# A change to a kernel

A Trainium2 kernel in raw Bass. Each change is traced through the code before it is run; then its result is given, and at the end why.

## The inputs

From the reference program:

~~~python
kernel_name = 'mk_xattn_ffn_d1_seqx_r4_0f6ec2'
~~~

The reference program's inputs, by name, type and shape:

~~~text
x: float32 [16, 256, 256]
ctx_1024: float32 [16, 256, 256]
L0_ffn_w_gate: float32 [704, 256]
L0_ffn_w_up: float32 [704, 256]
L0_ffn_w_down: float32 [256, 704]
~~~

## The kernel

This version passes the check below. Parts that the changes do not touch are left out, as marked.

~~~python
import concourse.bass as bass
from concourse import mybir
from contextlib import ExitStack
fp32 = mybir.dt.float32
bf16 = mybir.dt.bfloat16
int32 = mybir.dt.int32
ALU = mybir.AluOpType
ACT = mybir.ActivationFunctionType
AX = mybir.AxisListType
B, S, D = 16, 256, 256
H, DK = 16, 16
QT = S // 128
FI = 704
BLK = 16
TILES = B * QT
NT = 6
FH = FI // 2
HG = 4
NG = H // HG
EPS = 1e-5
PROD = 6 * DK
MAGIC, ONE, UP, TINY = 2.0 ** 22, 1 + 2.0 ** -21, 1 + 2.0 ** -23, 1e-12
WCOLS = 3 * NT * D
WS = WCOLS // B
LOTS = 8 + NT
ROWS = PROD + 2
RING = 4
CONSTS = 8
AHEAD = 24
LEAD = 3
class Step:
    def __init__(self, first, count, period, i=None):
        self.first, self.count, self.period, self.i = first, count, period, i
    def item(self, off):
        t = self.first + off
        return t if self.i is None else self.i * self.period + t
    def times(self, off, per, more=0):
        t = max(per * (self.first + off) + more, 0)
        return t if self.i is None else self.i * (self.period * per) + t
    def turn(self, off, ring, per=1):
        t = per * ((self.first + off) // ring + 1)
        return t if self.i is None else self.i * (self.period // ring * per) + t
    def slot(self, off, ring):
        return (self.first + off) % ring
    def has(self, off):
        return 0 <= self.first + off < self.count
# ... lines 47 to 54 left out
def attention_steps(eng, body, start=1):
    steps(eng, body, -LEAD, start, (B - LEAD - 1) // RING, RING, B - 1, B)
def ffn_steps(eng, body):
    steps(eng, body, 0, 5, (TILES - 8) // 2, 2, TILES + 3, TILES)
def program(nc, x, ctx_in, wg_in, wu_in, wd_in, out):
# ... lines 60 to 62 left out
    es = ExitStack()
    with es:
        def sb(name, shape, dt=fp32):
            return es.enter_context(nc.sbuf_tensor(name, shape, dt))
        def pb(name, shape, dt=fp32):
            return es.enter_context(nc.psum_tensor(name, shape, dt))
        def sem(name):
            return es.enter_context(nc.semaphore(name))
        X1 = sb("X1", [128, TILES * D])
        W = sb("W", [128, WCOLS])
        WN = [W[:, m * NT * D:(m + 1) * NT * D].rearrange("p (r c) -> p r c", c=D) for m in range(2)]
        WD = W[:, 2 * NT * D:].rearrange("p (r c) -> p r c", r=2)
        WC = sb("WC", [128, WS])
        wmax, winv = sb("wmax", [128, WS // BLK]), sb("winv", [128, WS // BLK])
        wscale = [sb(f"wscale{r}", [128, WS // BLK]) for r in range(2)]
        ident, identb = sb("ident", [128, 128]), sb("identb", [128, 128], bf16)
        below = sb("below", [128, 1])
        mhalf, ones = sb("mhalf", [128, QT]), sb("ones", [128, (ROWS - PROD) * H * S // 128], bf16)
        C = [sb(f"C{r}", [128, QT, D]) for r in range(RING)]
        QN = sb("QN", [128, QT, 2, DK, H // 2])
        REST = sb("REST", [128, QT, 2, DK, H // 2])
        KB = [sb(f"KB{r}", [128, 3, QT, 2, DK, H // 2], bf16) for r in range(2)]
        QB = [sb(f"QB{r}", [128, 3, QT, 2, DK, H // 2], bf16) for r in range(2)]
        KP = [sb(f"KP{r}", [128, 3, 512], bf16) for r in range(2)]
        QP = [sb(f"QP{r}", [128, 3, 512], bf16) for r in range(2)]
        KS = [sb(f"KS{r}", [128, H, S], bf16) for r in range(RING)]
        QS = [sb(f"QS{r}", [128, H, S], bf16) for r in range(RING)]
        VA = [sb(f"VA{r}", [128, QT, H, 32]) for r in range(2)]
        P = [sb(f"P{r}", [128, HG, QT, S]) for r in range(2)]
        OT = [sb(f"OT{r}", [128, NG, S]) for r in range(2)]
        stats = sb("stats", [128, QT, 6])
        mv = sb("mv", [128, QT, 2])
        ve = [sb(f"ve{r}", [128, QT]) for r in range(2)]
        rstd = [sb(f"rstd{r}", [128, QT]) for r in range(2)]
        MF = [sb(f"MF{r}", [128, QT, H]) for r in range(2)]
        MP = [sb(f"MP{r}", [128, QT, 2, H], bf16) for r in range(2)]
        MT = [sb(f"MT{r}", [2 * H, S], bf16) for r in range(2)]
        rden = sb("rden", [128, H])
        onrm = [sb(f"onrm{q}", [128, H, DK]) for q in range(QT)]
        fstats, fmv = sb("fstats", [128, 6]), [sb(f"fmv{r}", [128, 2]) for r in range(2)]
        fve = [sb(f"fve{r}", [128, 1]) for r in range(2)]
        frstd = [sb(f"frstd{r}", [128, 1]) for r in range(2)]
        xmax, xscale, xinv = ([sb(f"{n}{r}", [128, D // BLK]) for r in range(2)] for n in ("xmax", "xscale", "xinv"))
        hmax, hscale, hinv = ([sb(f"{n}{r}", [128, FI // BLK]) for r in range(2)] for n in ("hmax", "hscale", "hinv"))
        def carve(stack, *widths):
            words, at, carved = stack[:, :, :].rearrange("p h t -> p (h t)").bitcast(fp32), 0, []
            for w in widths:
                carved.append(words[:, at:at + w])
                at += w
            return carved
        WTR = [carve(z, 2 * FI)[0].rearrange("p (k c) -> p k c", k=2) for z in (KS[0], QS[0])]
        WDT = carve(KS[1], NT * D)[0].rearrange("p (k c) -> p k c", c=D)
        XN0, XN1, XC0, XC1, XQ0, XQ1, XT0, XT1 = carve(QS[1], *[D] * 8)
        XN = [XN0, XN1]
        XC = [XC0, XC1]
        XQ = [XQ0, XQ1]
        XT = [z.rearrange("p (k c) -> p k c", k=2) for z in (XT0, XT1)]
        (HN0, HC0, SG0), (HN1, HC1, SG1) = (carve(z, FI, FI, FH) for z in (KS[2], QS[2]))
        HN = [HN0, HN1]
        HC = [HC0, HC1]
        SG = [SG0, SG1]
        (HQ0, HQ1, OB0), (HT0, HT1, OB1) = (carve(z, NT * 128, NT * 128, D) for z in (KS[3], QS[3]))
        HQ = [HQ0, HQ1]
        HT = [z.rearrange("p (k c) -> p k c", k=NT) for z in (HT0, HT1)]
        OB = [OB0, OB1]
        SC = [pb(f"SC{r}", [128, QT, S]) for r in range(3)]
        MX = [pb(f"MX{r}", [128, QT, S]) for r in range(2)]
        PV = pb("PV", [128, 2, S])
        T = pb("T", [128, 2, 512])
        TA, TB = T[:, 0, :], T[:, 1, :]
        TA16, TB16 = TA.bitcast(bf16), TB.bitcast(bf16)
        GP = [MX[0][:, :, :].rearrange("p q s -> p (q s)")[:, 0:FH], SC[0][:, :, :].rearrange("p q s -> p (q s)")[:, 0:FH]]
        UPP = [PV[:, :, :].rearrange("p q s -> p (q s)")[:, 0:FH], SC[1][:, :, :].rearrange("p q s -> p (q s)")[:, 0:FH]]
        DP = SC[2][:, 0, :]
        XP = MX[1][:, 0, :].rearrange("p (k c) -> p k c", k=2)
        HP = T[:, :, :].rearrange("p a (b c) -> p (a b) c", c=128)[:, 0:NT, :]
# ... lines 139 to 141 left out
        consts = sem("consts")
# ... lines 143 to 150 left out
        sc_ready, exp_done = sem("sc_ready"), sem("exp_done")
        pv_done, pv_out = sem("pv_done"), sem("pv_out")
        o_den, o_norm, x1_ready = sem("o_den"), sem("o_norm"), sem("x1_ready")
        w_zeroed, w_loaded = sem("w_zeroed"), sem("w_loaded")
        w_seq, w_scaled, w_abs, w_c, w_grid, w_done = (sem(n) for n in
            ("w_seq", "w_scaled", "w_abs", "w_c", "w_grid", "w_done"))
        ones_ready, ones_out = sem("ones_ready"), sem("ones_out")
        w_tr, w_out = sem("w_tr"), sem("w_out")
        zeroed = sem("zeroed")
        h_abs, x_abs = sem("h_abs"), sem("x_abs")
        f_seq, fve_ready, frstd_ready = sem("f_seq"), sem("fve_ready"), sem("frstd_ready")
        x_seq, xc_ready, x_pool, xq_ready = sem("x_seq"), sem("xc_ready"), sem("x_pool"), sem("xq_ready")
        xp_ready, xt_ready, gu_ready, silu_done, h_done = (sem(n) for n in
            ("xp_ready", "xt_ready", "gu_ready", "silu_done", "h_done"))
        h_seq, hc_ready, h_pool, hq_ready = sem("h_seq"), sem("hc_ready"), sem("h_pool"), sem("hq_ready")
        hp_ready, ht_ready, down_ready, out_ready = (sem(n) for n in ("hp_ready", "ht_ready", "down_ready", "out_ready"))
        stored = [sem(f"stored{r}") for r in range(2)]
        passed = sem("passed")
        block = es.enter_context(nc.Block())
        def tiles(b):
            return bass.ds(b * (QT * D), QT * D)
        def gate(eng):
            eng.sem_inc(passed, 1)
        def by_parity(cols):
            return cols.rearrange("p (a e d) -> p e d a", e=2, d=DK)
        def tile(t):
            return X1[:, bass.ds(t * D, D)]
        def blocks(z):
            return z.rearrange("p (b k) -> p b k", k=BLK)
        def each(z):
            return z.unsqueeze(2).to_broadcast([128, z.shape[1], BLK])
        lots = []
        for m in range(2):
            for k in range(2):
                for a in range(2):
                    rs = range(3 * a, 3 * a + 3)
                    lots.append((WTR[m][:, k, 384 * a:min(FI, 384 * a + 384)],
                                 [WN[m][0:min(128, FI - 128 * r), r, 128 * k:128 * (k + 1)] for r in rs]))
        for c in range(NT):
            lots.append((WDT[:, c, :], [WD[:, r, 128 * c:128 * (c + 1)] for r in range(2)]))
        def w_bank(n):
            return MX[n % 2][:, :, :].rearrange("p q s -> p (q s)")
        def wslice(st, off):
            return W[:, bass.ds(st.item(off) * WS, WS)]
        @block.sync
        def _(sp):
            def load(b, r):
                sp.dma_start(X1[:, tiles(b)].rearrange("p (q c) -> p q c", q=QT),
                             x_d[:, bass.ds(b * QT, QT), :]).then_inc(loaded[r], 16)
                sp.dma_start(C[r][:, :, :], c_d[:, bass.ds(b * QT, QT), :]).then_inc(loaded[r], 16)
            def stack(dst, parts, order, r):
                for j, p in enumerate(order):
                    sp.dma_start(dst[DK * j:DK * (j + 1), :, :].rearrange("d h t -> d (h t)"),
                                 parts[:, p, :]).then_inc(stacked[r], 16)
            load(0, 0)
            sp.wait_ge(ones_ready, 1)
            for r in range(RING):
                sp.dma_start(KS[r][PROD:ROWS, :, :].rearrange("d h t -> d (h t)"), ones[:, :]).then_inc(ones_out, 16)
            load(1, 1)
            sp.wait_ge(w_zeroed, 4)
            for m, w in enumerate((wg_in, wu_in)):
                full = FI // 128
                sp.dma_start(WN[m][:, 0:full, :], w[0:full * 128, :].rearrange("(r p) c -> p r c", p=128)
                             ).then_inc(w_loaded, 16)
                sp.dma_start(WN[m][0:FI - full * 128, full, :], w[full * 128:FI, :]).then_inc(w_loaded, 16)
            sp.dma_start(WD[:, :, 0:FI], wd_in.rearrange("(r p) c -> p r c", p=128)).then_inc(w_loaded, 16)
            for b in range(2, RING):
                load(b, b)
            def attention_step(st):
                if st.first >= 0 and st.has(RING):
                    sp.wait_ge(v_ready, st.times(0, 1, 1))
                    gate(sp)
                    load(st.item(RING), st.slot(RING, RING))
                if st.has(LEAD):
                    r = st.slot(LEAD, RING)
                    sp.wait_ge(k_out, st.times(LEAD, 3, 3))
                    gate(sp)
                    sp.wait_ge(sc_ready, st.times(0, H, 1))
                    gate(sp)
                    stack(KS[r], KP[st.slot(LEAD, 2)], (0, 1, 2, 0, 1, 0), r)
                if st.has(1):
                    sp.wait_ge(mt_ready, st.times(1, 1, 1))
                    gate(sp)
                    r = st.slot(1, 2)
                    sp.dma_start(QS[st.slot(1, RING)][PROD:ROWS, :, :].rearrange("d h t -> d (h t)"),
                                 MT[r][:, :]).then_inc(m_stacked[r], 16)
                if st.has(LEAD):
                    sp.wait_ge(q_out, st.times(LEAD, 3, 3))
                    gate(sp)
                    stack(QS[r_q(st)], QP[st.slot(LEAD, 2)], (0, 0, 0, 1, 1, 2), r_q(st))
            def r_q(st):
                return st.slot(LEAD, RING)
            def ffn_step(st):
                if st.has(-3):
                    r = st.slot(-3, 2)
                    sp.wait_ge(out_ready, st.times(-3, 1, 1))
                    gate(sp)
                    sp.dma_start(o_d[:, bass.ds(st.item(-3), 1), :].rearrange("p a c -> p (a c)"),
                                 OB[r][:, :]).then_inc(stored[r], 16)
# ... lines 250 to 259 left out
        def _(pool):
# ... lines 261 to 344 left out
            def grid(z, c, sem_, wait_sem, st, off):
                pool.wait_ge(wait_sem, st.times(off, 1, 1))
                nc.gpsimd.tensor_tensor(z, z, c, ALU.add).then_inc(sem_, 1)
                pool.wait_ge(sem_, st.times(off, 2, 1))
                nc.gpsimd.tensor_tensor(z, z, c, ALU.subtract).then_inc(sem_, 1)
            def ffn_step(st):
                if st.has(-1) and st.first < TILES:
                    r = st.slot(-1, 2)
                    grid(HN[r][:, :], HC[r][:, :], h_pool, hc_ready, st, -1)
                if st.has(2):
                    r = st.slot(2, 2)
                    grid(XN[r][:, :], XC[r][:, :], x_pool, xc_ready, st, 2)
                    pool.wait_ge(x_pool, st.times(2, 2, 2))
                    pool.wait_ge(xp_ready, st.times(1, 1))
                    nc.gpsimd.tensor_tensor(blocks(XQ[r][:, :]), blocks(XN[r][:, :]), each(xscale[r][:, :]),
                                            ALU.mult).then_inc(xq_ready, 1)
                if st.has(3):
                    r = st.slot(3, 2)
                    pool.wait_ge(fve_ready, st.times(3, 1, 1))
                    nc.gpsimd.tensor_tensor(frstd[r][:, :], fve[r][:, :], mhalf[:, 0:1], ALU.pow).then_inc(frstd_ready, 1)
# ... lines 365 to 371 left out
            for r in range(2):
                nc.gpsimd.memset(HQ[r][:, FI:], 0.0).then_inc(zeroed, 1)
            ffn_steps(pool, ffn_step)
        @block.scalar
        def _(act):
            def part_out(parts, n, tr, out_sem, st):
                rs = st.slot(LEAD - 2, RING)
                act.wait_ge(tr, st.times(LEAD, 2, 1 + n // 2))
                if n == 0 and st.first + LEAD >= 2:
                    act.wait_ge(stacked[rs], st.turn(LEAD - 2, RING, 192))
                nc.scalar.activation(parts[:, n, :], (TA16[:, 0:512], TA16[:, 512:], TB16[:, 0:512])[n],
                                     ACT.Copy).then_inc(out_sem, 1)
            def exp(st, g, j):
                if not st.has(0):
                    return
                h = HG * g + j
                act.wait_ge(sc_ready, st.times(0, H, h + 2))
                if j == 0:
                    act.wait_ge(pv_done, st.times(0, NG, g - 1))
                nc.scalar.activation(P[g % 2][:, j, :, :], SC[h % 3][:, :, :], ACT.Exp,
                                     scale=0.25).then_inc(exp_done, 1)
            def evacuate(st, off, half):
                r = st.slot(off, 2)
                act.wait_ge(pv_done, st.times(off, NG, 2 * half + 2))
                if half == 0:
                    act.wait_ge(o_tr, st.times(off - 1, 2, 1))
                nc.scalar.activation(OT[r][:, 2 * half:2 * half + 2, :], PV[:, :, :], ACT.Copy).then_inc(pv_out, 1)
            def attention_step(st):
                for g in range(NG):
                    for j in range(HG):
                        exp(st, g, j)
                        if (g, j) == (0, 1) and st.has(LEAD - 1):
                            act.wait_ge(w_scaled, st.times(LEAD - 1, 1, 1))
                            act.wait_ge(w_grid, st.times(LEAD - 1, 2))
                            nc.scalar.activation(WC[:, :], wslice(st, LEAD - 1), ACT.Abs, scale=MAGIC).then_inc(w_abs, 1)
                        if (g, j) == (1, 0) and st.has(LEAD):
                            part_out(KP[st.slot(LEAD, 2)], 0, k_tr, k_out, st)
                        if (g, j) == (1, 2) and st.has(LEAD):
                            part_out(KP[st.slot(LEAD, 2)], 1, k_tr, k_out, st)
                        if (g, j) == (1, 0) and st.has(LEAD):
                            part_out(KP[st.slot(LEAD, 2)], 2, k_tr, k_out, st)
                        if (g, j) == (0, 2) and st.has(-1):
                            evacuate(st, -1, 1)
                        if (g, j) == (2, 3) and st.has(0):
                            evacuate(st, 0, 0)
                        if (g, j) == (3, 1) and st.has(LEAD):
                            part_out(QP[st.slot(LEAD, 2)], 0, q_tr, q_out, st)
                        if (g, j) == (3, 3) and st.has(LEAD):
                            part_out(QP[st.slot(LEAD, 2)], 1, q_tr, q_out, st)
                        if (g, j) == (3, 3) and st.has(LEAD):
                            part_out(QP[st.slot(LEAD, 2)], 2, q_tr, q_out, st)
            def silu(st, a):
                act.wait_ge(gu_ready, st.times(0, 4, 2 * a + 1))
                act.wait_ge(h_done, st.times(-1, 2, a + 1))
                nc.scalar.activation(SG[a][:, :], GP[a], ACT.Silu).then_inc(silu_done, 1)
            def ffn_step(st):
                if st.has(0):
                    silu(st, 0)
                if st.has(-1) and st.first < TILES:
                    r = st.slot(-1, 2)
                    act.wait_ge(h_abs, st.times(-1, 2, 1))
                    nc.scalar.activation(HC[r][:, :], HC[r][:, :], ACT.Relu, bias=below[:, :]).then_inc(h_abs, 1)
                    act.wait_ge(h_abs, st.times(-1, 2, 2))
                    nc.scalar.activation(HC[r][:, :], HC[r][:, :], ACT.Copy, bias=MAGIC * ONE).then_inc(hc_ready, 1)
                if st.has(-2):
                    r = st.slot(-2, 2)
                    act.wait_ge(hp_ready, st.times(-2, 1, 1))
                    act.wait_ge(down_ready, st.times(-3, 1))
                    nc.scalar.activation(HT[r][:, :, :], HP, ACT.Copy).then_inc(ht_ready, 1)
                if st.has(1):
                    r = st.slot(1, 2)
                    act.wait_ge(xp_ready, st.times(1, 1, 1))
                    act.wait_ge(gu_ready, st.times(0, 4))
                    nc.scalar.activation(XT[r][:, :, :], XP, ACT.Copy).then_inc(xt_ready, 1)
                if st.has(2):
                    r = st.slot(2, 2)
                    act.wait_ge(x_seq, st.times(2, 6, 6))
                    nc.scalar.activation(XC[r][:, :], XN[r][:, :], ACT.Abs, scale=MAGIC).then_inc(x_abs, 1)
                if st.has(0):
                    silu(st, 1)
                    r = st.slot(0, 2)
                    act.wait_ge(h_seq, st.times(0, 5, 5))
                    nc.scalar.activation(HC[r][:, :], HN[r][:, :], ACT.Abs, scale=MAGIC).then_inc(h_abs, 1)
            attention_steps(act, attention_step)
            for t in (-3, -2):
                ffn_step(Step(t, TILES, 2))
            attention_step(Step(B - 1, B, RING))
            attention_step(Step(B, B, RING))
            ffn_step(Step(-1, TILES, 2))
            ffn_steps(act, ffn_step)
        @block.vector
        def _(dve):
            nc.vector.memset(ones[:, :], 1.0).then_inc(ones_ready, 1)
            def maximum(st, g, j):
                off, h = divmod(HG * g + j + AHEAD, H)
                if not st.has(off):
                    return
                dve.wait_ge(mx_ready, st.times(off, H, h + 1))
                nc.vector.tensor_reduce(MF[st.slot(off, 2)][:, :, h:h + 1], MX[h % 2][:, :, :], AX.X, ALU.max,
                                        negate=True).then_inc(mx_done, 1)
            def statistics(st):
                b, rc = st.item(LEAD), st.slot(LEAD, RING)
                dve.wait_ge(loaded[rc], st.turn(LEAD, RING, 32))
                for q in range(QT):
                    nc.vector.bn_stats(stats[:, q, :], X1[:, bass.ds(b * (QT * D) + q * D, D)]).then_inc(stats_seq, 1)
# ... lines 477 to 481 left out
            def variance(st):
                dve.wait_ge(stats_seq, st.times(LEAD, 4, 4))
                nc.vector.tensor_scalar(ve[st.slot(LEAD, 2)][:, :], mv[:, :, 1], EPS, None, ALU.add).then_inc(ve_ready, 1)
            def normalise(st, q):
                r, b = st.slot(LEAD, 2), st.item(LEAD)
                dve.wait_ge(rstd_ready, st.times(LEAD, 1, 1))
                dve.wait_ge(q_parts, st.times(LEAD, 1))
                nc.vector.tensor_scalar(QN[:, q, :, :, :],
                                        by_parity(X1[:, bass.ds(b * (QT * D) + q * D, D)]),
                                        mv[:, q, 0:1], rstd[r][:, q:q + 1],
                                        ALU.subtract, ALU.mult).then_inc(qn_ready, 1)
            def maxima_high(st):
                r = st.slot(1, 2)
                dve.wait_ge(mx_done, st.times(1, H, H))
                nc.vector.tensor_copy(MP[r][:, :, 0, :], MF[r][:, :, :]).then_inc(m_hi, 1)
            def maxima_low(st):
                r = st.slot(1, 2)
                dve.wait_ge(m_hi, st.times(1, 1, 1))
                nc.vector.tensor_tensor(MP[r][:, :, 1, :], MF[r][:, :, :], MP[r][:, :, 0, :],
                                        ALU.subtract).then_inc(m_parts, 1)
            def maxima_out(st):
                r = st.slot(1, 2)
# ... lines 504 to 508 left out
            def denominators(st, q):
                dve.wait_ge(o_tr, st.times(-1, 2, q + 2))
                nc.vector.reciprocal(rden[:, :], heads[:, :, DK]).then_inc(o_den, 1)
            def output(st, q):
                dve.wait_ge(x1_ready, st.times(-2, QT, q + 1))
                dve.wait_ge(o_den, st.times(-1, 2, q + 1))
                nc.vector.tensor_tensor(onrm[q][:, :, :], heads[:, :, 0:DK],
                                        rden[:, :].unsqueeze(2).to_broadcast([128, H, DK]),
                                        ALU.mult).then_inc(o_norm, 1)
            def limits(amax, scale, inv, sem_, per, first, st, off):
                dve.wait_ge(sem_, st.times(off, per, first))
                nc.vector.tensor_scalar(scale, amax, 1 / 6, TINY, ALU.mult, ALU.max).then_inc(sem_, 1)
                nc.vector.tensor_scalar(inv, amax, UP / 6, TINY * UP, ALU.mult, ALU.max).then_inc(sem_, 1)
            def invert(inv, sem_, per, first, st, off):
                dve.wait_ge(sem_, st.times(off, per, first + 2))
                nc.vector.reciprocal(inv, inv).then_inc(sem_, 1)
            def scales(amax, scale, inv, sem_, per, first, st, off):
                limits(amax, scale, inv, sem_, per, first, st, off)
                invert(inv, sem_, per, first, st, off)
                dve.wait_ge(sem_, st.times(off, per, first + 3))
            def weight_maxima(st):
                if st.first == -LEAD:
                    dve.wait_ge(w_loaded, 80)
                dve.wait_ge(w_scaled, st.times(LEAD, 1))
                nc.vector.tensor_reduce(wmax[:, :], blocks(wslice(st, LEAD)), AX.X, ALU.max,
                                        apply_absolute_value=True).then_inc(w_seq, 1)
            def weight_limits(st):
                limits(wmax[:, :], wscale[st.slot(LEAD, 2)][:, :], winv[:, :], w_seq, 4, 1, st, LEAD)
            def weight_inverses(st):
                invert(winv[:, :], w_seq, 4, 1, st, LEAD)
            def round_weights(st):
                dve.wait_ge(w_abs, st.times(LEAD - 1, 1, 1))
                nc.vector.tensor_scalar(WC[:, :], WC[:, :], MAGIC * ONE, None, ALU.max).then_inc(w_c, 1)
            def weights_out(n):
                dve.wait_ge(w_tr, n + 1)
                dst = lots[n][0]
                nc.vector.tensor_copy(dst, w_bank(n)[:, 0:dst.shape[1]]).then_inc(w_out, 1)
            def attention_step(st):
                for g in range(NG):
                    for j in range(HG):
                        maximum(st, g, j)
                        if (g, j) == (0, 1) and st.has(LEAD):
                            statistics(st)
                        if (g, j) == (0, 1) and st.has(LEAD):
                            aggregate(st)
                        if (g, j) == (0, 2) and st.has(LEAD):
                            variance(st)
                        if (g, j) == (1, 1) and st.has(LEAD):
                            weight_maxima(st)
                        if (g, j) == (1, 2) and st.has(LEAD):
                            weight_limits(st)
                        if (g, j) == (2, 3) and st.has(LEAD):
                            weight_inverses(st)
                        if (g, j) == (1, 0) and st.has(LEAD):
                            normalise(st, 0)
                        if (g, j) == (1, 0) and st.has(LEAD):
                            normalise(st, 1)
                        if (g, j) == (2, 0) and st.has(1):
                            maxima_high(st)
                        if (g, j) == (2, 0) and st.has(1):
                            maxima_low(st)
                        if (g, j) == (2, 0) and st.has(-1):
                            denominators(st, 0)
                        if (g, j) == (2, 1) and st.has(-1):
                            output(st, 0)
                        if (g, j) == (2, 2) and st.has(1):
                            maxima_out(st)
                        if (g, j) == (2, 2) and st.has(-1):
                            denominators(st, 1)
                        if (g, j) == (2, 2) and st.has(-1):
                            output(st, 1)
                        if (g, j) == (1, 3) and st.has(LEAD - 1):
                            round_weights(st)
                        if st.first == B - 1 and HG * g + j < LOTS:
                            weights_out(HG * g + j)
            def inner(st, a):
                dve.wait_ge(gu_ready, st.times(0, 4, 2 * a + 2))
                dve.wait_ge(silu_done, st.times(0, 2, a + 1))
                dve.wait_ge(hq_ready, st.times(-1, 1))
                nc.vector.tensor_tensor(HN[st.slot(0, 2)][:, a * FH:(a + 1) * FH], UPP[a], SG[a][:, :],
                                        ALU.mult).then_inc(h_done, 1)
            def result(st):
                r = st.slot(-3, 2)
                dve.wait_ge(down_ready, st.times(-3, 1, 1))
                if st.first - 3 >= 2:
                    dve.wait_ge(stored[r], st.turn(-5, 2, 16))
                nc.vector.tensor_tensor(OB[r][:, :], DP, tile(st.item(-3)), ALU.add).then_inc(out_ready, 1)
            def ffn_step(st):
                r, rs = st.slot(2, 2), st.slot(3, 2)
                if st.has(2):
                    dve.wait_ge(frstd_ready, st.times(2, 1, 1))
                    dve.wait_ge(xq_ready, st.times(1, 1))
                    nc.vector.tensor_scalar(XN[r][:, :], tile(st.item(2)), fmv[r][:, 0:1], frstd[r][:, 0:1],
                                            ALU.subtract, ALU.mult).then_inc(x_seq, 1)
                if st.has(-3):
                    result(st)
                if st.has(2):
                    dve.wait_ge(x_seq, st.times(2, 6, 1))
                    nc.vector.tensor_reduce(xmax[r][:, :], blocks(XN[r][:, :]), AX.X, ALU.max,
                                            apply_absolute_value=True).then_inc(x_seq, 1)
                if st.has(3):
                    dve.wait_ge(x1_ready, st.times(3, 1, 1))
# ... lines 611 to 622 left out
                if st.has(3):
                    dve.wait_ge(f_seq, st.times(3, 2, 2))
                    nc.vector.tensor_scalar(fve[rs][:, :], fmv[rs][:, 1:2], EPS, None, ALU.add).then_inc(fve_ready, 1)
                if st.has(2):
                    dve.wait_ge(x_seq, st.times(2, 6, 5))
                    nc.vector.tensor_tensor(blocks(XN[r][:, :]), blocks(XN[r][:, :]), each(xinv[r][:, :]),
                                            ALU.mult).then_inc(x_seq, 1)
                if st.has(0):
                    inner(st, 1)
                if st.has(2):
                    dve.wait_ge(x_abs, st.times(2, 1, 1))
                    nc.vector.tensor_scalar(XC[r][:, :], XC[r][:, :], MAGIC * ONE, None, ALU.max).then_inc(xc_ready, 1)
                if st.has(0):
                    r = st.slot(0, 2)
                    dve.wait_ge(h_done, st.times(0, 2, 2))
                    nc.vector.tensor_reduce(hmax[r][:, :], blocks(HN[r][:, :]), AX.X, ALU.max,
                                            apply_absolute_value=True).then_inc(h_seq, 1)
                    scales(hmax[r][:, :], hscale[r][:, :], hinv[r][:, :], h_seq, 5, 1, st, 0)
                    nc.vector.tensor_tensor(blocks(HN[r][:, :]), blocks(HN[r][:, :]), each(hinv[r][:, :]),
                                            ALU.mult).then_inc(h_seq, 1)
                if st.first == TILES:
                    r = st.slot(-1, 2)
                    dve.wait_ge(h_abs, st.times(-1, 2, 1))
                    nc.vector.tensor_scalar(HC[r][:, :], HC[r][:, :], MAGIC * ONE, None, ALU.max).then_inc(hc_ready, 1)
                    dve.wait_ge(hc_ready, st.times(-1, 1, 1))
                    nc.vector.tensor_tensor(HN[r][:, :], HN[r][:, :], HC[r][:, :], ALU.add).then_inc(h_pool, 1)
                    dve.wait_ge(h_pool, st.times(-1, 2, 1))
                    nc.vector.tensor_tensor(HN[r][:, :], HN[r][:, :], HC[r][:, :], ALU.subtract).then_inc(h_pool, 1)
                if st.has(-1):
                    r = st.slot(-1, 2)
                    dve.wait_ge(h_pool, st.times(-1, 2, 2))
                    dve.wait_ge(hp_ready, st.times(-2, 1))
                    nc.vector.tensor_tensor(blocks(HQ[r][:, 0:FI]), blocks(HN[r][:, :]), each(hscale[r][:, :]),
                                            ALU.mult).then_inc(hq_ready, 1)
            attention_steps(dve, attention_step)
            for t in (-3, -2):
# ... lines 659 to 664 left out
        def _(pe):
            def transpose_part(src, n, bank):
                for e in range(2):
                    for q in range(QT):
# ... lines 669 to 672 left out
                return last
            def keys(st, bank):
                src = KB[st.slot(LEAD, 2)]
                if bank == 0:
                    pe.wait_ge(k_parts, st.times(LEAD, 1, 1))
                    pe.wait_ge(q_out, st.times(LEAD, 3))
                    transpose_part(src, 0, TA16)
                    transpose_part(src, 1, TA16).then_inc(k_tr, 1)
                else:
                    pe.wait_ge(q_out, st.times(LEAD, 3))
# ... lines 683 to 740 left out
            def values(st, g, k):
                off, g = (0, g - 1) if g else (-1, NG - 1)
                if not st.has(off):
                    return
                r = st.slot(off, 2)
                if k == 0:
                    pe.wait_ge(exp_done, st.times(off, H, HG * (g + 1)))
                    if g == 0:
                        pe.wait_ge(v_ready, st.times(off, 1, 1))
                    if g % 2 == 0:
                        pe.wait_ge(pv_out, st.times(off, 2, g // 2))
                for j in range(HG):
                    last = nc.tensor.matmul(PV[32 * j:32 * (j + 1), g % 2, :], VA[r][:, k, HG * g + j, :],
                                            P[g % 2][:, j, k, :], start=(k == 0), stop=(k == QT - 1))
                if k == QT - 1:
                    last.then_inc(pv_done, 1)
            def transpose_weights(n):
                if n == 0:
                    pe.wait_ge(w_done, B)
                    pe.wait_ge(mx_done, B * H)
                if n >= 2:
                    pe.wait_ge(w_out, n - 1)
                for j, src in enumerate(lots[n][1]):
                    rows = src.shape[0]
                    last = nc.tensor.transpose(w_bank(n)[:, 128 * j:128 * j + rows], src, ident[0:rows, 0:rows])
                last.then_inc(w_tr, 1)
            def attention_step(st):
                for g in range(NG):
                    for j in range(HG):
                        scores(st, g, j)
                        max_scores(st, g, j)
                        if (g, j) == (1, 1) and st.has(LEAD):
                            keys(st, 0)
                        if (g, j) == (1, 1) and st.has(LEAD):
                            keys(st, 1)
                        if (g, j) == (2, 0) and st.has(-1):
                            outputs(st, 0)
                        if (g, j) == (2, 2) and st.has(1):
                            maxima(st)
                        if (g, j) == (2, 3) and st.has(-1):
                            outputs(st, 1)
                        if (g, j) == (3, 0) and st.has(LEAD):
                            queries(st, 0)
                        if (g, j) == (3, 2) and st.has(LEAD):
                            queries(st, 1)
                        if st.first == B - 1 and HG * g + j < LOTS:
                            transpose_weights(HG * g + j)
                        if j == 1:
                            values(st, g, 0)
                        if j == 3:
                            values(st, g, 1)
            def inner(st, a, m):
                if m == 0:
                    if a == 0:
                        pe.wait_ge(xt_ready, st.times(0, 1, 1))
                    pe.wait_ge(h_done, st.times(-1, 2, a + 1))
                for k in range(2):
                    last = nc.tensor.matmul((GP, UPP)[m][a], XT[st.slot(0, 2)][:, k, :],
                                            WTR[m][:, k, a * FH:(a + 1) * FH], start=(k == 0), stop=(k == 1))
                last.then_inc(gu_ready, 1)
            def ffn_step(st):
                if st.has(0):
                    inner(st, 0, 0)
                    inner(st, 0, 1)
                if st.has(1):
                    r = st.slot(1, 2)
                    pe.wait_ge(xq_ready, st.times(1, 1, 1))
                    pe.wait_ge(xt_ready, st.times(0, 1, 1))
                    for k in range(2):
                        last = nc.tensor.transpose(XP[:, k, :], XQ[r][:, 128 * k:128 * (k + 1)], ident[:, :])
                    last.then_inc(xp_ready, 1)
                if st.has(0):
                    inner(st, 1, 0)
                if st.has(-2):
                    r = st.slot(-2, 2)
                    pe.wait_ge(hq_ready, st.times(-2, 1, 1))
                    if st.first == 2:
                        pe.wait_ge(zeroed, 2)
                    pe.wait_ge(ht_ready, st.times(-2, 1))
                    for c in range(NT):
                        last = nc.tensor.transpose(HP[:, c, :], HQ[r][:, 128 * c:128 * (c + 1)], ident[:, :])
                    last.then_inc(hp_ready, 1)
                if st.has(0):
                    inner(st, 1, 1)
                if st.has(-2):
                    r = st.slot(-2, 2)
                    pe.wait_ge(ht_ready, st.times(-2, 1, 1))
                    pe.wait_ge(out_ready, st.times(-2, 1))
                    for c in range(NT):
                        last = nc.tensor.matmul(DP, HT[r][:, c, :], WDT[:, c, :], start=(c == 0), stop=(c == NT - 1))
                    last.then_inc(down_ready, 1)
            pe.wait_ge(consts, CONSTS)
            pe.wait_ge(ones_out, 16 * RING)
            attention_steps(pe, attention_step)
            for t in (-3, -2):
                ffn_step(Step(t, TILES, 2))
            attention_step(Step(B - 1, B, RING))
            pe.wait_ge(w_out, LOTS)
            ffn_step(Step(-1, TILES, 2))
            attention_step(Step(B, B, RING))
            ffn_steps(pe, ffn_step)
_INS = ["x", "ctx_1024", "L0_ffn_w_gate", "L0_ffn_w_up", "L0_ffn_w_down"]
def kernel(**inputs):
# ... lines 844 to 848 left out
    for name in _INS:
        a = np.ascontiguousarray(inputs[name])
        arrays[f"in_{name}"] = a
        args.append(nc.dram_tensor(f"in_{name}", a.shape, mybir.dt.from_np(a.dtype), kind="ExternalInput").ap())
    args.append(nc.dram_tensor("out_0", (B, S, D), fp32, kind="ExternalOutput").ap())
# ... lines 854 to 857 left out
~~~

## The check

Each version is built for the chip and then run in the instruction-level simulator with its race detector on. The run must end, and the outputs must be finite and agree with the reference within bounds. A version can fail by a data race, a semaphore race, a deadlock, NaN or inf, wrong values, a read of memory that it has not written, or a refusal by the build. The simulator fills memory that was never written with NaN and refuses most reads of bytes that still belong to an earlier tile.

## Change 1, to the kernel above

~~~diff
--- before.py
+++ after.py
@@ -3,7 +3,7 @@
 from contextlib import ExitStack
 fp32 = mybir.dt.float32
 bf16 = mybir.dt.bfloat16
-int32 = mybir.dt.int32
+fp32r = mybir.dt.float32r
 ALU = mybir.AluOpType
 ACT = mybir.ActivationFunctionType
 AX = mybir.AxisListType
@@ -79,14 +79,32 @@
         below = sb("below", [128, 1])
         mhalf, ones = sb("mhalf", [128, QT]), sb("ones", [128, (ROWS - PROD) * H * S // 128], bf16)
         C = [sb(f"C{r}", [128, QT, D]) for r in range(RING)]
+        negident = sb("negident", [128, 128], fp32r)
+        stage = es.enter_context(ExitStack())
+        def sa(name, shape, dt=fp32):
+            return stage.enter_context(nc.sbuf_tensor(name, shape, dt))
+        KB = [sa(f"KB{r}", [128, 3, QT, 2, DK, H // 2], bf16) for r in range(2)]
+        QB = [sa(f"QB{r}", [128, 3, QT, 2, DK, H // 2], bf16) for r in range(2)]
+        KP = [sa(f"KP{r}", [128, 3, 512], bf16) for r in range(2)]
+        QP = [sa(f"QP{r}", [128, 3, 512], bf16) for r in range(2)]
+        KS, QS = [None] * RING, [None] * RING
+        for r in range(RING):
+            KS[r], QS[r] = (sa(f"{n}S{r}", [128, H, S], bf16) for n in "KQ")
+        stage.close()
+        WH = [sa(f"WH{m}", [128, 2, FI], fp32r) for m in range(2)]
+        WL = [sa(f"WL{m}", [128, 2, FI], fp32r) for m in range(2)]
+        WDH, WDL = (sa(f"WD{n}", [128, NT, D], fp32r) for n in "HL")
+        XH, XL = ([sa(f"X{n}{r}", [128, 2, 128], fp32r) for r in range(2)] for n in "HL")
+        XN, XC, XQ = ([sa(f"{n}{r}", [128, D]) for r in range(2)] for n in ("XN", "XC", "XQ"))
+        HN, HC = ([sa(f"{n}{r}", [128, FI]) for r in range(2)] for n in ("HN", "HC"))
+        SG = [sa(f"SG{r}", [128, FH]) for r in range(2)]
+        HQ = [sa(f"HQ{r}", [128, NT * 128]) for r in range(2)]
+        HH, HL = ([sa(f"H{n}{r}", [128, NT, 128], fp32r) for r in range(2)] for n in "HL")
+        OB = [sa(f"OB{r}", [128, D]) for r in range(2)]
+        stage.close()
+        shared = sb("shared", [128, (8 * 3 * 512 + 2 * RING * H * S) // 2])
         QN = sb("QN", [128, QT, 2, DK, H // 2])
         REST = sb("REST", [128, QT, 2, DK, H // 2])
-        KB = [sb(f"KB{r}", [128, 3, QT, 2, DK, H // 2], bf16) for r in range(2)]
-        QB = [sb(f"QB{r}", [128, 3, QT, 2, DK, H // 2], bf16) for r in range(2)]
-        KP = [sb(f"KP{r}", [128, 3, 512], bf16) for r in range(2)]
-        QP = [sb(f"QP{r}", [128, 3, 512], bf16) for r in range(2)]
-        KS = [sb(f"KS{r}", [128, H, S], bf16) for r in range(RING)]
-        QS = [sb(f"QS{r}", [128, H, S], bf16) for r in range(RING)]
         VA = [sb(f"VA{r}", [128, QT, H, 32]) for r in range(2)]
         P = [sb(f"P{r}", [128, HG, QT, S]) for r in range(2)]
         OT = [sb(f"OT{r}", [128, NG, S]) for r in range(2)]
@@ -104,27 +122,6 @@
         frstd = [sb(f"frstd{r}", [128, 1]) for r in range(2)]
         xmax, xscale, xinv = ([sb(f"{n}{r}", [128, D // BLK]) for r in range(2)] for n in ("xmax", "xscale", "xinv"))
         hmax, hscale, hinv = ([sb(f"{n}{r}", [128, FI // BLK]) for r in range(2)] for n in ("hmax", "hscale", "hinv"))
-        def carve(stack, *widths):
-            words, at, carved = stack[:, :, :].rearrange("p h t -> p (h t)").bitcast(fp32), 0, []
-            for w in widths:
-                carved.append(words[:, at:at + w])
-                at += w
-            return carved
-        WTR = [carve(z, 2 * FI)[0].rearrange("p (k c) -> p k c", k=2) for z in (KS[0], QS[0])]
-        WDT = carve(KS[1], NT * D)[0].rearrange("p (k c) -> p k c", c=D)
-        XN0, XN1, XC0, XC1, XQ0, XQ1, XT0, XT1 = carve(QS[1], *[D] * 8)
-        XN = [XN0, XN1]
-        XC = [XC0, XC1]
-        XQ = [XQ0, XQ1]
-        XT = [z.rearrange("p (k c) -> p k c", k=2) for z in (XT0, XT1)]
-        (HN0, HC0, SG0), (HN1, HC1, SG1) = (carve(z, FI, FI, FH) for z in (KS[2], QS[2]))
-        HN = [HN0, HN1]
-        HC = [HC0, HC1]
-        SG = [SG0, SG1]
-        (HQ0, HQ1, OB0), (HT0, HT1, OB1) = (carve(z, NT * 128, NT * 128, D) for z in (KS[3], QS[3]))
-        HQ = [HQ0, HQ1]
-        HT = [z.rearrange("p (k c) -> p k c", k=NT) for z in (HT0, HT1)]
-        OB = [OB0, OB1]
         SC = [pb(f"SC{r}", [128, QT, S]) for r in range(3)]
         MX = [pb(f"MX{r}", [128, QT, S]) for r in range(2)]
         PV = pb("PV", [128, 2, S])
@@ -154,16 +151,17 @@
         w_zeroed, w_loaded = sem("w_zeroed"), sem("w_loaded")
         w_seq, w_scaled, w_abs, w_c, w_grid, w_done = (sem(n) for n in
             ("w_seq", "w_scaled", "w_abs", "w_c", "w_grid", "w_done"))
-        ones_ready, ones_out = sem("ones_ready"), sem("ones_out")
+        ones_ready, ones_out, neg_ready = sem("ones_ready"), sem("ones_out"), sem("neg_ready")
         w_tr, w_out = sem("w_tr"), sem("w_out")
         zeroed = sem("zeroed")
         h_abs, x_abs = sem("h_abs"), sem("x_abs")
         f_seq, fve_ready, frstd_ready = sem("f_seq"), sem("fve_ready"), sem("frstd_ready")
         x_seq, xc_ready, x_pool, xq_ready = sem("x_seq"), sem("xc_ready"), sem("x_pool"), sem("xq_ready")
-        xp_ready, xt_ready, gu_ready, silu_done, h_done = (sem(n) for n in
-            ("xp_ready", "xt_ready", "gu_ready", "silu_done", "h_done"))
+        xp_ready, xh_ready, xsub_ready, xt_ready = (sem(n) for n in ("xp_ready", "xh_ready", "xsub_ready", "xt_ready"))
+        gu_ready, silu_done, h_done = sem("gu_ready"), sem("silu_done"), sem("h_done")
         h_seq, hc_ready, h_pool, hq_ready = sem("h_seq"), sem("hc_ready"), sem("h_pool"), sem("hq_ready")
-        hp_ready, ht_ready, down_ready, out_ready = (sem(n) for n in ("hp_ready", "ht_ready", "down_ready", "out_ready"))
+        hp_ready, hh_ready, hsub_ready, ht_ready = (sem(n) for n in ("hp_ready", "hh_ready", "hsub_ready", "ht_ready"))
+        down_ready, out_ready, wh_out = sem("down_ready"), sem("out_ready"), sem("wh_out")
         stored = [sem(f"stored{r}") for r in range(2)]
         passed = sem("passed")
         block = es.enter_context(nc.Block())
@@ -184,10 +182,11 @@
             for k in range(2):
                 for a in range(2):
                     rs = range(3 * a, 3 * a + 3)
-                    lots.append((WTR[m][:, k, 384 * a:min(FI, 384 * a + 384)],
+                    cols = slice(384 * a, min(FI, 384 * a + 384))
+                    lots.append(((WH[m][:, k, cols], WL[m][:, k, cols]),
                                  [WN[m][0:min(128, FI - 128 * r), r, 128 * k:128 * (k + 1)] for r in rs]))
         for c in range(NT):
-            lots.append((WDT[:, c, :], [WD[:, r, 128 * c:128 * (c + 1)] for r in range(2)]))
+            lots.append(((WDH[:, c, :], WDL[:, c, :]), [WD[:, r, 128 * c:128 * (c + 1)] for r in range(2)]))
         def w_bank(n):
             return MX[n % 2][:, :, :].rearrange("p q s -> p (q s)")
         def wslice(st, off):
@@ -420,6 +419,12 @@
                             part_out(QP[st.slot(LEAD, 2)], 1, q_tr, q_out, st)
                         if (g, j) == (3, 3) and st.has(LEAD):
                             part_out(QP[st.slot(LEAD, 2)], 2, q_tr, q_out, st)
+                        if st.first == B - 1 and HG * g + j < LOTS:
+                            weights_out(HG * g + j)
+            def weights_out(n):
+                act.wait_ge(w_tr, n + 1)
+                dst = lots[n][0][0]
+                nc.scalar.activation(dst, w_bank(n)[:, 0:dst.shape[1]], ACT.Copy).then_inc(wh_out, 1)
             def silu(st, a):
                 act.wait_ge(gu_ready, st.times(0, 4, 2 * a + 1))
                 act.wait_ge(h_done, st.times(-1, 2, a + 1))
@@ -433,22 +438,29 @@
                     nc.scalar.activation(HC[r][:, :], HC[r][:, :], ACT.Relu, bias=below[:, :]).then_inc(h_abs, 1)
                     act.wait_ge(h_abs, st.times(-1, 2, 2))
                     nc.scalar.activation(HC[r][:, :], HC[r][:, :], ACT.Copy, bias=MAGIC * ONE).then_inc(hc_ready, 1)
-                if st.has(-2):
-                    r = st.slot(-2, 2)
-                    act.wait_ge(hp_ready, st.times(-2, 1, 1))
-                    act.wait_ge(down_ready, st.times(-3, 1))
-                    nc.scalar.activation(HT[r][:, :, :], HP, ACT.Copy).then_inc(ht_ready, 1)
                 if st.has(1):
                     r = st.slot(1, 2)
                     act.wait_ge(xp_ready, st.times(1, 1, 1))
                     act.wait_ge(gu_ready, st.times(0, 4))
-                    nc.scalar.activation(XT[r][:, :, :], XP, ACT.Copy).then_inc(xt_ready, 1)
+                    nc.scalar.activation(XH[r][:, :, :], XP, ACT.Copy).then_inc(xh_ready, 1)
                 if st.has(2):
                     r = st.slot(2, 2)
                     act.wait_ge(x_seq, st.times(2, 6, 6))
                     nc.scalar.activation(XC[r][:, :], XN[r][:, :], ACT.Abs, scale=MAGIC).then_inc(x_abs, 1)
+                if st.has(1):
+                    act.wait_ge(xsub_ready, st.times(1, 1, 1))
+                    nc.scalar.activation(XL[st.slot(1, 2)][:, :, :], XP, ACT.Copy).then_inc(xt_ready, 1)
+                if st.has(-2):
+                    r = st.slot(-2, 2)
+                    act.wait_ge(hp_ready, st.times(-2, 1, 1))
+                    act.wait_ge(down_ready, st.times(-4, 1, 1))
+                    nc.scalar.activation(HH[r][:, :, :], HP, ACT.Copy).then_inc(hh_ready, 1)
                 if st.has(0):
                     silu(st, 1)
+                if st.has(-2):
+                    act.wait_ge(hsub_ready, st.times(-2, 1, 1))
+                    nc.scalar.activation(HL[st.slot(-2, 2)][:, :, :], HP, ACT.Copy).then_inc(ht_ready, 1)
+                if st.has(0):
                     r = st.slot(0, 2)
                     act.wait_ge(h_seq, st.times(0, 5, 5))
                     nc.scalar.activation(HC[r][:, :], HN[r][:, :], ACT.Abs, scale=MAGIC).then_inc(h_abs, 1)
@@ -462,6 +474,8 @@
         @block.vector
         def _(dve):
             nc.vector.memset(ones[:, :], 1.0).then_inc(ones_ready, 1)
+            dve.wait_ge(consts, CONSTS)
+            nc.vector.tensor_scalar(negident[:, :], ident[:, :], -1.0, None, ALU.mult).then_inc(neg_ready, 1)
             def maximum(st, g, j):
                 off, h = divmod(HG * g + j + AHEAD, H)
                 if not st.has(off):
@@ -540,9 +554,10 @@
                 dve.wait_ge(w_abs, st.times(LEAD - 1, 1, 1))
                 nc.vector.tensor_scalar(WC[:, :], WC[:, :], MAGIC * ONE, None, ALU.max).then_inc(w_c, 1)
             def weights_out(n):
-                dve.wait_ge(w_tr, n + 1)
-                dst = lots[n][0]
-                nc.vector.tensor_copy(dst, w_bank(n)[:, 0:dst.shape[1]]).then_inc(w_out, 1)
+                dve.wait_ge(wh_out, n + 1)
+                high, low = lots[n][0]
+                nc.vector.tensor_tensor(low, w_bank(n)[:, 0:low.shape[1]], high.bitcast(fp32),
+                                        ALU.subtract).then_inc(w_out, 1)
             def attention_step(st):
                 for g in range(NG):
                     for j in range(HG):
@@ -600,8 +615,6 @@
                     dve.wait_ge(xq_ready, st.times(1, 1))
                     nc.vector.tensor_scalar(XN[r][:, :], tile(st.item(2)), fmv[r][:, 0:1], frstd[r][:, 0:1],
                                             ALU.subtract, ALU.mult).then_inc(x_seq, 1)
-                if st.has(-3):
-                    result(st)
                 if st.has(2):
                     dve.wait_ge(x_seq, st.times(2, 6, 1))
                     nc.vector.tensor_reduce(xmax[r][:, :], blocks(XN[r][:, :]), AX.X, ALU.max,
@@ -627,6 +640,8 @@
                     dve.wait_ge(x_seq, st.times(2, 6, 5))
                     nc.vector.tensor_tensor(blocks(XN[r][:, :]), blocks(XN[r][:, :]), each(xinv[r][:, :]),
                                             ALU.mult).then_inc(x_seq, 1)
+                if st.has(-3):
+                    result(st)
                 if st.has(0):
                     inner(st, 1)
                 if st.has(2):
@@ -790,18 +805,22 @@
                         if j == 3:
                             values(st, g, 1)
             def inner(st, a, m):
+                r = st.slot(0, 2)
                 if m == 0:
                     if a == 0:
                         pe.wait_ge(xt_ready, st.times(0, 1, 1))
                     pe.wait_ge(h_done, st.times(-1, 2, a + 1))
-                for k in range(2):
-                    last = nc.tensor.matmul((GP, UPP)[m][a], XT[st.slot(0, 2)][:, k, :],
-                                            WTR[m][:, k, a * FH:(a + 1) * FH], start=(k == 0), stop=(k == 1))
+                terms = [(x, w) for x, w in ((XL[r], WH[m]), (XH[r], WL[m]), (XH[r], WH[m]))]
+                for i, (x, w) in enumerate(terms):
+                    for k in range(2):
+                        last = nc.tensor.matmul((GP, UPP)[m][a], x[:, k, :], w[:, k, a * FH:(a + 1) * FH],
+                                                start=(i == 0 and k == 0), stop=(i == 2 and k == 1))
                 last.then_inc(gu_ready, 1)
+            def low_part(bank, high):
+                return nc.tensor.matmul(bank, negident[:, :], high, start=False, stop=True, skip_group_check=True)
             def ffn_step(st):
                 if st.has(0):
                     inner(st, 0, 0)
-                    inner(st, 0, 1)
                 if st.has(1):
                     r = st.slot(1, 2)
                     pe.wait_ge(xq_ready, st.times(1, 1, 1))
@@ -810,7 +829,23 @@
                         last = nc.tensor.transpose(XP[:, k, :], XQ[r][:, 128 * k:128 * (k + 1)], ident[:, :])
                     last.then_inc(xp_ready, 1)
                 if st.has(0):
+                    inner(st, 0, 1)
+                if st.has(-3):
+                    r = st.slot(-3, 2)
+                    pe.wait_ge(ht_ready, st.times(-3, 1, 1))
+                    pe.wait_ge(out_ready, st.times(-3, 1))
+                    terms = [(x, w) for x, w in ((HL[r], WDH), (HH[r], WDL), (HH[r], WDH))]
+                    for i, (x, w) in enumerate(terms):
+                        for c in range(NT):
+                            last = nc.tensor.matmul(DP, x[:, c, :], w[:, c, :], start=(i == 0 and c == 0),
+                                                    stop=(i == 2 and c == NT - 1))
+                    last.then_inc(down_ready, 1)
+                if st.has(0):
                     inner(st, 1, 0)
+                if st.has(1):
+                    pe.wait_ge(xh_ready, st.times(1, 1, 1))
+                    low_part(MX[1][:, 0, :], XH[st.slot(1, 2)][:, :, :].rearrange("p k t -> p (k t)")
+                             ).then_inc(xsub_ready, 1)
                 if st.has(-2):
                     r = st.slot(-2, 2)
                     pe.wait_ge(hq_ready, st.times(-2, 1, 1))
@@ -824,12 +859,11 @@
                     inner(st, 1, 1)
                 if st.has(-2):
                     r = st.slot(-2, 2)
-                    pe.wait_ge(ht_ready, st.times(-2, 1, 1))
-                    pe.wait_ge(out_ready, st.times(-2, 1))
-                    for c in range(NT):
-                        last = nc.tensor.matmul(DP, HT[r][:, c, :], WDT[:, c, :], start=(c == 0), stop=(c == NT - 1))
-                    last.then_inc(down_ready, 1)
+                    pe.wait_ge(hh_ready, st.times(-2, 1, 1))
+                    low_part(TA, HH[r][:, 0:4, :].rearrange("p k t -> p (k t)"))
+                    low_part(TB[:, 0:256], HH[r][:, 4:6, :].rearrange("p k t -> p (k t)")).then_inc(hsub_ready, 1)
             pe.wait_ge(consts, CONSTS)
+            pe.wait_ge(neg_ready, 1)
             pe.wait_ge(ones_out, 16 * RING)
             attention_steps(pe, attention_step)
             for t in (-3, -2):
~~~

### Trace

1. The diff, in order.
- `int32` gives way to `fp32r`.
- SBUF: adds `negident`. A `stage` stack allocates the attention buffers (KB, QB, KP, QP, KS, QS) and closes. It then allocates the FFN buffers from the same base and closes again, and `shared` reserves the span. The `carve` views go.
- Semaphores: adds `neg_ready`, `xh_ready`, `xsub_ready`, `hh_ready`, `hsub_ready`, `wh_out`.
- `lots`: each target becomes a high and low pair.
- Scalar: `weights_out` added to step B-1. XT and HT copies become XH/XL and HH/HL, with the HT part moved.
- Vector: builds `negident`; `weights_out` becomes a subtraction; `result` moves later.
- PE: `inner` has three products, `low_part` is added, the down matmul moves to `has(-3)`, and a `neg_ready` wait is added.

2. Does `shared` cover both layouts? KB, QB, KP, QP are eight tensors of 3·512·2 = 3072 B, 24576 B. KS and QS are eight of 8192 B, 65536 B. The sum is 90112 B, and `shared` is 22528 words, also 90112 B. The FFN set: WH 11264, WL 11264, WDH/WDL 12288, XH/XL 4096, XN/XC/XQ 6144, HN/HC 11264, SG 2816, HQ 6144, HH/HL 12288, OB 2048: 79616 B. It fits. Net growth is `negident`, 512 B per partition.

3. Do weights overwrite live attention data? Taking allocation in order, WH lies at 0..11264 (KB, QB), WL at 11264..22528 (QB, KP, QP), WDH/WDL up to 34816 (QP, KS0, QS0). Batch 15's parts are last used in step 12, and KP/QP are then read by `stack` DMAs. The first write follows `w_tr`, which follows `pe.wait_ge(mx_done, B * H)` on PE. Max scores of batch 15 consume the stacked data, though the wait for `stacked` sits in the left-out `max_scores`. KS0/QS0 held batch 12, scored in step 12. The printed order supports these writes.

4. XN (38912..40960, in QS0), XC and XQ (up to 45056, in KS1) are first written at FFN step -2. Those slots held batches 12 and 13. Vector has by then passed maxima of batch 15, computed by PE in step 14 (`AHEAD` 24: heads 8 to 15), after the scores of batch 13. HL and OB reach KS3, the slot of batch 15, but first writes come at FFN steps 2 and 3. No overlap fault appears.

5. Weight lots. Scalar waits `w_tr` n+1, writes high, increments `wh_out`. Vector waits `wh_out` n+1, reads the same bank and high, writes low, increments `w_out`. PE reuses bank n%2 after `w_out` n-1. Scalar and Vector reads of one bank are ordered by `wh_out`. The subtraction has one PSUM and one SBUF input, which the Trainium skill permits. LOTS = 14 fits the 16 slots of step B-1.

6. Arithmetic of `low_part`: the transposes leave X in MX[1] half a bank, then `start=False` adds `-I · XH`. The skill's PSUM page says an fp32 transpose does set the written bits, so the addition accumulates. The two transposes write disjoint columns, so the sum is X − XH. This is sound if reached.

7. When does PE first reach the new X `low_part`? Its guard is `if st.has(1)`. For FFN step -3 the item is -2, and for step -2 it is -1: both skipped. For step -1 the item is 0, so it runs. PE then executes `pe.wait_ge(xh_ready, st.times(1, 1, 1))`, that is 1·0 + 1 = 1. Who raises `xh_ready`? Only Scalar, in its own `ffn_step`, on `nc.scalar.activation(XH[r]...).then_inc(xh_ready, 1)`, under the same guard, so in Scalar's `ffn_step(Step(-1, TILES, 2))`.

8. Orders of the two engines after step B-1, neither altered by the diff:
- PE: `attention_step(Step(B - 1...))`, `pe.wait_ge(w_out, LOTS)`, `ffn_step(Step(-1...))`, `attention_step(Step(B...))`.
- Scalar: `attention_step(Step(B - 1...))`, `attention_step(Step(B...))`, `ffn_step(Step(-1...))`.
So Scalar must complete attention step 16 before raising `xh_ready`. Does anything in its step 16 need PE's step 16?

9. Scalar step 16: `exp` returns because `has(0)` is false. At (0, 2) `st.has(-1)` holds (item 15), so `evacuate(st, -1, 1)` runs: `act.wait_ge(pv_done, st.times(off, NG, 2 * half + 2))` = 4·15 + 4 = 64.
How many `pv_done` increments has PE made before its step 16? `values` for g = 0 serves the previous batch's group 3, and g = 1, 2, 3 serve groups 0, 1, 2 of the current one. Through step 15 that is 15 full batches, 60, plus three for batch 15: 63. The 64th comes from `values(st, 0, 1)` in PE's step 16, item off = -1, g = 3.

10. Test for an escape. PE cannot enter step 16 until its FFN step -1 ends. In that step, `xp_ready` needs XQ, and its other printed waits compute to 0 (`xt_ready` with times(0,1,1) = 0), so nothing but `xh_ready` blocks it there on Scalar's queue. The XQ inputs come from Scalar's FFN step -2 (`x_abs`), which precedes Scalar's step 15. The PE wait on `xh_ready` follows unconditionally. The removed version of that stretch on PE had only the transpose and `xp_ready`, with no wait for Scalar's copy. So PE holds at `xh_ready` ≥ 1, Scalar holds at `pv_done` ≥ 64 with 63, and each wait's sole remaining source lies behind the other. The cycle is closed on printed lines.

11. Remaining places. The H path is self-consistent in order: PE waits `hh_ready` at step t after transposing, and Scalar issues HH before `silu(st, 1)`, HL after. The three products in `inner` form one group per bank. `negident` is built after `consts`; whether Vector itself feeds `consts` is in left-out lines. fp32r operands are written by Scalar and Vector as outputs declared fp32r, and the negident matmul matches XH in dtype. No build refusal shows.

12. Weighing: layout, weight handover and PSUM subtraction hold on the printed lines. The cycle between PE's FFN step -1 and Scalar's attention step 16 depends on no timing and is met on every schedule. The forecast is a deadlock shortly after the weights are transposed.

Verdict before the run: it deadlocks (chance of passing: 4 in 100).

### Result

The version deadlocked.

~~~text
DeadlockException: Deadlock detected!
simulate(): machine quiescent with 44 timeline(s) still parked — deadlock:
  core 0 I-1044: parked on SemWait { wait: SyncWait { sync_type: semaphore, id: 157, ant_name: Some("xc_ready"), wait_mode: sem_ge_imm, wait_value: Some(2), wait_reg: None }, receive_overhead_ns: 35 }
  core 0 I-1934: parked on SemWait { wait: SyncWait { sync_type: semaphore, id: 132, ant_name: Some("pv_done"), wait_mode: sem_ge_imm, wait_value: Some(64), wait_reg: None }, receive_overhead_ns: 8 }
  core 0 I-3184: parked on SemWait { wait: SyncWait { sync_type: semaphore, id: 152, ant_name: Some("x_abs"), wait_mode: sem_ge_imm, wait_value: Some(2), wait_reg: None }, receive_overhead_ns: 7 }
  core 0 I-347: parked on SemWait { wait: SyncWait { sync_type: semaphore, id: 176, ant_name: Some("out_ready"), wait_mode: sem_ge_imm, wait_value: Some(1), wait_reg: None }, receive_overhead_ns: 0 }
  core 0 I-5505: parked on SemWait { wait: SyncWait { sync_type: semaphore, id: 161, ant_name: Some("xh_ready"), wait_mode: sem_ge_imm, wait_value: Some(1), wait_reg: None }, receive_overhead_ns: 29 }
[cut]
~~~

## Trying a fix

Steps 7 to 10 found it: the messages "xh_ready" 1 and "pv_done" 64 are PE's and Scalar's waits in that cycle. Scalar must issue FFN step -1 before attention step B. Delaying PE's step instead would leave Vector at "x_abs" 2, behind Scalar's `xp_ready` wait.

~~~diff
--- before.py
+++ after.py
@@ -469,6 +469,6 @@
                 ffn_step(Step(t, TILES, 2))
             attention_step(Step(B - 1, B, RING))
+            ffn_step(Step(-1, TILES, 2))
             attention_step(Step(B, B, RING))
-            ffn_step(Step(-1, TILES, 2))
             ffn_steps(act, ffn_step)
         @block.vector
~~~

Scalar's FFN step -1 then needs `xp_ready` 1, `x_seq` 12 and `xsub_ready` 1, all raised before PE or Vector needs Scalar's attention step 16. The later FFN waits follow in order. The hidden risk is `low_part`: if each transpose starts its own group, the last one clears the written bits of its neighbours in the bank, and the subtraction overwrites there. That would give wrong values. Chance of passing: 62 in 100.

The patched version gave wrong values.

~~~text
output 0 (16, 256, 256): relative error 2.240e-02 (under 2e-2 is asked for); farthest at (1, 125, 198): 0.513202428817749 for 0.8298425674438477
~~~

### A second try, on top of the first

The first fault is gone: the run ends, and wrong values that it hid now show, 2.240e-02 against 2e-2. Step 6 counts on both transposes leaving their written bits set. The likely cause is that each `nc.tensor.transpose` opens its own group. The Trainium skill's page "PSUM — Partial Sum Buffer" says that a first matmul clears the bits of its whole bank, data kept. So the transpose of k=1 clears the bits of k=0; in `HP`, only c=3 and c=5 keep theirs. `low_part` then overwrites with -XH or -HH, and the high product cancels. A repair that keeps `low_part` must leave every column's bit set. Plain matmuls by `ident` give the same transposes with a printed `start`, set only on the first of each bank: k=0, c=0 and c=4.

~~~diff
--- before.py
+++ after.py
@@ -827,5 +827,6 @@
                     pe.wait_ge(xt_ready, st.times(0, 1, 1))
                     for k in range(2):
-                        last = nc.tensor.transpose(XP[:, k, :], XQ[r][:, 128 * k:128 * (k + 1)], ident[:, :])
+                        last = nc.tensor.matmul(XP[:, k, :], XQ[r][:, 128 * k:128 * (k + 1)], ident[:, :],
+                                                start=(k == 0), stop=True, skip_group_check=True)
                     last.then_inc(xp_ready, 1)
                 if st.has(0):
@@ -854,5 +855,6 @@
                     pe.wait_ge(ht_ready, st.times(-2, 1))
                     for c in range(NT):
-                        last = nc.tensor.transpose(HP[:, c, :], HQ[r][:, 128 * c:128 * (c + 1)], ident[:, :])
+                        last = nc.tensor.matmul(HP[:, c, :], HQ[r][:, 128 * c:128 * (c + 1)], ident[:, :],
+                                                start=(c % 4 == 0), stop=True, skip_group_check=True)
                     last.then_inc(hp_ready, 1)
                 if st.has(0):
~~~

The first matmul of a bank clears its bits, later ones find theirs clear, overwrite and set them, and `low_part` adds the negative high part everywhere. All operands are finite, the padding of `HQ` being zeroed, so the identity's zeros add nothing. Waits and increments are unchanged. The risks are that the values have another source, since the transpose's flag is not printed, and that an fp32 product by the identity may round. Chance of passing: 77 in 100.

The patched version passed the check.

The runs confirm that the cycle is gone and that the second patch brings the values within bounds; the patched version was not run on a chip. It cures the fault. It gives up transpose mode for plain products by `ident`, and batch 15's last evacuation now follows Scalar's FFN step -1. The `XP` and `HP` hunks were run only together, so neither is proven alone, and the transpose's own flag stays unprinted. The first try also rests on Vector's order of steps, which stands in the left-out lines 659 to 664; the message "x_abs" 2 shows only that Vector had reached its FFN step -1.

## Why change 1 failed

The rule of the deadlock comes from the code: a queue cannot issue past its wait, and each wait's only remaining source lies behind the other. The Scalar order is old. It was safe because PE's FFN step -1 then ended at `xp_ready`, with no wait on Scalar's FFN step -1. A chip would hang too, since both semaphores can never reach their values.

The second fault has its rule in the PSUM page of the Trainium skill: a matmul without `first_mm` adds only where the written bit is set, and a matmul with it clears the bits of its whole bank in the quadrants that it writes. When a later matmul is to add onto a result, no other write with `first_mm` may come between them in the same bank and quadrants. Before the change nothing was added onto these transposes: Scalar only copied them out, and cleared bits leave the data in place. That the transposes clear the bits is likely, not printed; the run of the second patch fits it, though that patch also leaves transpose mode.

The trace in hindsight. The forecast of a deadlock was right; steps 7 to 10 decided it. Step 6 is likely false: "the sum is X − XH. This is sound if reached". An fp32 transpose does set its bits, but the next one in the bank likely clears them again. Step 12's "PSUM subtraction hold" falls with it, and the H path had the same fault. The first run, with only the order mended, ended with wrong values; the patched version, with `start` set only at `k == 0` and `c % 4 == 0`, passed. Step 3 rested partly on the left-out `max_scores`.

To carry over. When a change adds a wait on another engine inside a step, compare the order in which both engines run their steps, and count the semaphores each still needs from the other. Before a `start=False` matmul that is to add onto several results in one bank, check that each result's bits are set and that no later write in that bank and those quadrants clears them before the addition.
